# A change to a kernel

A Trainium2 kernel in raw Bass. Each change is traced through the code before it is run; then its result is given, and at the end why.

## The inputs

From the reference program:

~~~python
kernel_name = 'mk_decoder_postln_d1_seqx_r8_83a17e'
~~~

The reference program's inputs, by name, type and shape:

~~~text
x: float32 [16, 128, 128]
ctx_1024: float32 [16, 128, 128]
L0_attn_Wq: float32 [128, 128]
L0_attn_Wk: float32 [128, 128]
L0_attn_Wv: float32 [128, 128]
L0_attn_Wb: float32 [128, 4]
L0_attn_wq_conv: float32 [128, 4]
L0_attn_wk_conv: float32 [128, 4]
L0_attn_wv_conv: float32 [128, 4]
L0_attn_fir_long: float32 [4, 32, 64]
L0_attn_fir_short: float32 [4, 32, 5]
L0_attn_Wg1: float32 [144, 128]
L0_attn_bg1: float32 [128]
L0_attn_Wg2: float32 [128, 4]
L0_attn_bg2: float32 [4]
L0_attn_logit_temp: float32 [1]
L0_attn_conv_res_logit: float32 [4]
L0_attn_Wres: float32 [128, 4]
L0_attn_bres: float32 [4]
L0_attn_Wog1: float32 [136, 64]
L0_attn_bog1: float32 [64]
L0_attn_Wog2: float32 [64, 1]
L0_attn_bog2: float32 [1]
L0_attn_norm_w: float32 [32]
L0_attn_Wo: float32 [128, 128]
L0_xattn_Wq: float32 [128, 128]
L0_xattn_Wk: float32 [128, 128]
L0_xattn_Wv: float32 [128, 128]
L0_ffn_Wg: float32 [128, 8]
L0_ffn_W1: float32 [8, 128, 256]
L0_ffn_b1: float32 [8, 256]
L0_ffn_W2: float32 [8, 256, 128]
L0_ffn_b2: float32 [8, 128]
~~~

## The kernel

This version passes the check below. Parts that the changes do not touch are left out, as marked.

~~~python
from contextlib import ExitStack
import concourse.bass as bass
from concourse import mybir
F32 = mybir.dt.float32
I32 = mybir.dt.int32
ALU = mybir.AluOpType
ACT = mybir.ActivationFunctionType
AX = mybir.AxisListType
B, L, D = 16, 128, 128
H, DH = 4, 32
G = 4
NG = B // G
# ... lines 13 to 18 left out
NQKV = 3 * D
TAPS = 4
# ... lines 21 to 32 left out
RB = {}
_at = 0
for _name, _n in (("gate_bias", 2 * H), ("bg2", 4), ("temp", 1), ("static", H), ("bog2", 1)):
    RB[_name] = (_at, _at + _n)
    _at += _n
RB_N = _at
CB = {}
_at = 0
for _name, _n in (("bg1", 1), ("bog1", 1), ("norm", 1), ("short", SHORT), ("b1", 2 * E)):
# ... lines 42 to 44 left out
def decoder_kernel(nc, x, ctx_in, wbundle, rbundle, cbundle, ws, wog2, taps_long, w1, w2, b2, tables, decay,
                   blocks_dram, inverse_dram, out):
    stack = ExitStack()
    with stack:
# ... lines 49 to 53 left out
        rb = sb("rb", [128, RB_N])
# ... lines 55 to 67 left out
        wtap = sb("wtap", [128, TAPS, NQKV])
        diag_short = sb("diag_short", [128, SHORT, 128])
        wo_n = sb("wo_n", [128, D])
        temp = sb("temp", [128, 8])
        bg2_t = sb("bg2_t", [128, G, 4])
        static_g = sb("static_g", [128, H])
        half_bog2 = sb("half_bog2", [128, 1])
        def w_of(name):
            a, b = WB[name]
            return wb[:, a:b]
        def r_of(name):
            a, b = RB[name]
            return rb[:, a:b]
        def c_of(name, i=0):
            a, _ = CB[name]
            return cb[:, a + i:a + i + 1]
# ... lines 84 to 130 left out
        xa = over3(G, D)
        xt = over3(G, D)
        xa_c = over3(G, L)
        c_g = over3(G, D)
# ... lines 135 to 177 left out
        w_in = sem("w_in")
# ... lines 179 to 185 left out
        xa_in = sem("xa_in")
        xt_in = sem("xt_in")
        ctx_loaded = sem("ctx_loaded")
# ... lines 189 to 191 left out
        act_step = sem("act_step")
        names = ("ident_ready pool_const act_const dve_const "
                 "vrev_ps vrev_kept xt_ps xc_ready proj_ready proj_free silu_ready zsum_ready tanh_ready sq_ready k_ready kb_ready "
                 "vb_ready v_kept q_ps q_c kh_ps kh_cready kb_ps kb_c gram_ps gram_kept "
                 "solved fir_ps fir_c firt_ps fir_kept a_ps r_ready d_ps u_ready o_ps oc_ready ot_ps delta_ready "
# ... lines 197 to 213 left out
        def give_credits(eng, who):
            for n, k in CREDITS[who].items():
                eng.sem_inc(s[n], k)
        settled = {who: sem("settled_" + who) for who in ("act", "dve")}
        def settle(eng, who):
            eng.sem_inc(settled[who], 1)
        block = stack.enter_context(nc.Block())
        EARLY_LOADS, LATE_LOADS = 4, 8
        CW = 16
        CHUNKS = D // CW
        @block.sync
        def _(sp):
            sp.sem_inc(stored, 16)
            def every_partition(source, a, n):
                return bass.AP(tensor=source.tensor, offset=a, ap=[[0, 128], [1, n]])
            sp.dma_start(x_g[:, :, :], x[0:G].rearrange("b t c -> t b c")).then_inc(x_in, 16)
            for dst, source in ((wb[:, :], wbundle),
                                (rb[:, :], every_partition(rbundle, 0, RB_N)),
                                (wtap[:, :, :].rearrange("p t n -> p (t n)"),
                                 every_partition(rbundle, RB_N, TAPS * NQKV)),
                                (cb[:, :], cbundle)):
                sp.dma_start(dst, source).then_inc(w_in, 16)
            for dst, source in ((ws_sb[:, :], ws), (wog2_sb[:, :], wog2),
                                (tab[:, :, :], tables), (decay_sb[:, :], decay), (b2_sb[:, :], b2),
                                (w1_sb[:, :, :], w1.rearrange("e d h -> d e h")),
                                (w2_sb[:, :, 0, :], w2[:, 0:128, :].rearrange("e h d -> h e d")),
                                (w2_sb[:, :, 1, :], w2[:, 128:256, :].rearrange("e h d -> h e d"))):
                sp.dma_start(dst, source).then_inc(w_late, 16)
            with sp.Fori(1, NG) as g:
                sp.wait_ge(s["xt_ps"], g)
                sp.dma_start(x_g[:, :, :], x[bass.ds(g * G, G)].rearrange("b t c -> t b c")).then_inc(x_in, 16)
            for g in range(NG):
                sp.wait_ge(s["gram_kept"], 2 * H * (g + 1) + credit["gram_kept"])
                for n in range(NC):
                    rows = slice(CH * n, CH * n + CH)
                    sp.dma_start(blocks_dram[GP * g:GP * g + GP, n].rearrange("r j i -> j r i"),
                                 as_t[rows, GP * g:GP * g + GP, 0, rows]).then_inc(blocks_out, 16)
            sp.wait_ge(blocks_out, 16 * NG * NC)
            sp.wait_ge(s["v_kept"], NG + credit["v_kept"])
            sp.wait_ge(s["vb_ready"], NG + credit["vb_ready"])
# ... lines 254 to 259 stand in the diff
            sp.wait_ge(inverse_out, 16)
# ... lines 261 to 270 stand in the diff
            def load_x(g):
                sp.wait_ge(s["x1_ready"], g + credit["x1_ready"])
                sp.dma_start(xa, x[bass.ds(g * G, G)].rearrange("b t c -> t b c")).then_inc(xa_in, 16)
            def load_ctx(g):
                sp.wait_ge(s["ct_ps"], g)
                sp.dma_start(c_g, ctx_in[bass.ds(g * G, G)].rearrange("b t c -> t b c")).then_inc(ctx_loaded, 16)
            def store(g):
                sp.wait_ge(s["fin_ready"], g + 1 + credit["fin_ready"])
                sp.dma_start(out[bass.ds(g * G, G)].rearrange("b t c -> t b c"), fin).then_inc(stored, 16)
            load_ctx(1)
            load_xt(1)
            load_x(1)
            with sp.Fori(2, NG) as g:
                load_xt(g)
                load_ctx(g)
                load_x(g)
                store(g - 2)
            store(NG - 2)
            store(NG - 1)
            sp.wait_ge(stored, 16 * (NG + 1))
        @block.gpsimd
        def _(pool):
            give_credits(pool, "pool")
            pool.memset(ident[:, :], 0.0).then_inc(pool_step, 1)
            pool.memset(masks[:, :, :], 1.0).then_inc(pool_step, 1)
            pool.memset(tie[:, :, :, :], 1.0).then_inc(pool_step, 1)
            pool.memset(xc_pad[:, :, :], 0.0).then_inc(pool_step, 1)
            pool.memset(vc_pad[:, :, :], 0.0).then_inc(pool_step, 1)
            pool.memset(kh_c[:, :, :, :], 0.0).then_inc(pool_step, 1)
            pool.memset(inv[:, :, :, :], 0.0).then_inc(pool_step, 1)
            for k, scale in enumerate((1 / D, 1 / (H * DH * DH), 1 / D, 1 / H)):
                pool.memset(stat_scale[:, :].rearrange("p (a k) -> p a k", k=4)[:, :, k], scale).then_inc(pool_step, 1)
            pool.memset(flip[:, :], 0.0).then_inc(pool_step, 1)
            pool.wait_ge(pool_step, 12)
            pool.affine_select(out=flip[:, :], in_=flip[:, :], compare_op=ALU.not_equal, fill=1.0, base=1 - L,
                               pattern=[[1, 128]], channel_multiplier=1).then_inc(pool_step, 1)
            pool.affine_select(out=ident[:, :], in_=ident[:, :], compare_op=ALU.not_equal, fill=1.0, base=0,
                               pattern=[[-1, 128]], channel_multiplier=1).then_inc(s["ident_ready"], 1)
            pool.affine_select(out=masks[:, 0, :], in_=masks[:, 0, :], compare_op=ALU.is_gt, fill=0.0, base=0,
                               pattern=[[1, L]], channel_multiplier=-1).then_inc(s["pool_const"], 1)
            pool.affine_select(out=masks[:, 1, :], in_=masks[:, 1, :], compare_op=ALU.is_ge, fill=0.0, base=0,
# ... lines 312 to 332 left out
        def _(pe):
# ... lines 334 to 344 left out
            def project(g, b):
# ... lines 346 to 348 left out
                for k in range(TAPS):
                    first = PAD - TAPS + 1 + k
                    pe.matmul(pr[:, 0:NQKV], xc_pad[:, b, first:first + L], wtap[:, k, :],
                              start=(k == 0), stop=(k == TAPS - 1))
                pe.matmul(pr[:, NQKV:NQKV + 2 * H], xc_pad[:, b, PAD:PAD + L], w_of("gates"),
# ... lines 354 to 364 left out
                pe.wait_ge(s["vrev_kept"], g + 1)
                transposes(3, kh_g).then_inc(s["kh_ps"], 1)
                pe.wait_ge(s["kb_ready"], g + 1)
                pe.wait_ge(s["q_c"], g + 1)
                transposes(0, kb_g).then_inc(s["kb_ps"], 1)
            def products(g, r):
                pe.wait_ge(s["kb_c"], g + 1 + credit["kb_c"])
                pe.wait_ge(s["kh_cready"], g + 1)
                for h in range(H):
                    pe.wait_ge(s["gram_kept"], g * 2 * H + r * H + h + 1 - H + credit["gram_kept"])
                    for b in (2 * r, 2 * r + 1):
                        last = pe.matmul(ps[4 + h][:, (b % 2) * 2 * L:(b % 2 + 1) * 2 * L], kh_c[:, h, b, :],
                                         kq_c[:, b, :, :].rearrange("p k t -> p (k t)"), start=True, stop=True)
                    last.then_inc(s["gram_ps"], 1)
            def project_step(g, more):
                project(g, 0)
                keys_transposed(g - 1)
                project(g, 1)
                project(g, 2)
                products(g - 1, 0)
                project(g, 3)
                products(g - 1, 1)
                if more:
                    x_transposed(g + 1)
                q_transposed(g, more)
                v_reversed(g)
            x_transposed(0)
            pe.wait_ge(s["dve_const"], 1)
            pe.wait_ge(w_in, 16 * EARLY_LOADS)
            for b in range(G):
                project(0, b)
            x_transposed(1)
            q_transposed(0, True)
            v_reversed(0)
            with pe.Fori(1, NG - 1) as g:
                project_step(g, True)
            project_step(NG - 1, False)
            keys_transposed(NG - 1)
            for r in range(2):
                products(NG - 1, r)
            pe.wait_ge(s["v_kept"], NG + credit["v_kept"])
# ... lines 406 to 411 stand in the diff
                        pe.wait_ge(s["vc_ready"], g - 1)
                    transposes(g % 2, src[:, g * G:g * G + G, 3, :]).then_inc(s["vt_ps"], 1)
                if g:
                    pe.wait_ge(s["vc_ready"], g)
                    if g >= 3:
                        pe.wait_ge(s["short_ready"], g - 2)
                    for b in range(G):
                        for k in range(SHORT):
                            last = pe.matmul(bank(2 + (g - 1) % 2)[:, b, :], v_columns[(g - 1) % 2][:, b, k:k + L],
                                             diag_short[:, k, :], start=(k == 0), stop=(k == SHORT - 1))
                    last.then_inc(s["short_ps"], 1)
            for k in range(CHUNKS + 1):
                if k < CHUNKS:
                    pe.wait_ge(toep_in[k % 2], 16 * (k // 2 + 1))
                    if k < 2:
                        pe.wait_ge(s["vc_ready"], NG)
                    else:
                        pe.wait_ge(s["fir_c"], k - 1)
                    for c in range(CW):
                        last = pe.matmul(ps[k % 2][c % 4 * 32:c % 4 * 32 + B, c // 4 * L:(c // 4 + 1) * L],
                                         src[:, :, 2, k * CW + c],
                                         toep[:, k % 2, c, :], start=True, stop=True)
                    last.then_inc(s["fir_ps"], 1)
                if k:
                    pe.wait_ge(s["fir_c"], k)
                    if k < 3:
                        pe.wait_ge(s["short_ready"], NG)
                    else:
                        pe.wait_ge(s["fir_kept"], k - 2)
                    transposes(2 + (k - 1) % 2, fir_c[:, (k - 1) % 2, :, :]).then_inc(s["firt_ps"], 1)
            def xat(g):
                pe.wait_ge(xt_in, 16 * (g + 1))
                pe.wait_ge(s["onc_ready"], g + credit["onc_ready"])
                transposes(0, xt).then_inc(s["xat_ps"], 1)
            def source_gate(g):
                pe.wait_ge(s["xac_ready"], g + 1)
                pe.wait_ge(s["x1_ready"], g + credit["x1_ready"])
                pe.matmul(ps[1][:, :], w_of("g1"), xa_c.rearrange("p b t -> p (b t)"), start=True, stop=False)
                pe.wait_ge(s["st_ready"], g + 1)
                transposes(0, st, 32).then_inc(s["st_ps"], 1)
                pe.wait_ge(s["stc_ready"], g + 1)
                pe.matmul(ps[1][:, :], ws_sb[:, 0:D], st_c, start=False, stop=True).then_inc(s["h1_ps"], 1)
            def source_logits(g):
                pe.wait_ge(s["h1_ready"], g + 1)
                for b in range(G):
                    last = pe.matmul(ps[0][:, b * 4:b * 4 + 4], h1[:, b * L:(b + 1) * L], w_of("g2"),
                                     start=True, stop=True)
                last.then_inc(s["logit_ps"], 1)
                pe.matmul(ps[1][0:64, :], w_of("og1"), xa_c.rearrange("p b t -> p (b t)"), start=True, stop=False)
# ... lines 461 to 474 left out
            def wo(g):
                pe.wait_ge(s["onc_ready"], g + 1 + credit["onc_ready"])
                for b in range(G):
                    last = pe.matmul(bank(1)[:, b, :], on_c[:, b, :], wo_n[:, :], start=True, stop=True)
                last.then_inc(s["wo_ps"], 1)
            def ct(g):
                pe.wait_ge(ctx_loaded, 16 * (g + 1))
                pe.wait_ge(s["x2_ready"], g + credit["x2_ready"])
                transposes(2, c_g).then_inc(s["ct_ps"], 1)
            def values(g):
                pe.wait_ge(s["cc_ready"], g + 1)
                for b in range(G):
                    last = pe.matmul(bank(2)[:, b, :], c_c[:, b, :], w_of("xv"), start=True, stop=True)
                last.then_inc(s["vh_ps"], 1)
            def keys(g):
                pe.wait_ge(s["vh_ready"], g + 1)
                pe.wait_ge(s["sum_started"], g + credit["sum_started"])
                pe.matmul(ps[2][:, :], w_of("xk"), c_c.rearrange("p b t -> p (b t)"), start=True, stop=True)
                pe.matmul(ps[3][:, :], w_of("xkr"), c_c.rearrange("p b t -> p (b t)"),
# ... lines 494 to 498 left out
            def queries(g):
                pe.wait_ge(s["x1c_ready"], g + 1)
                pe.matmul(ps[2][:, :], w_of("xq"), x1_c.rearrange("p b t -> p (b t)"), start=True, stop=True)
                pe.matmul(ps[3][:, :], w_of("xqr"), x1_c.rearrange("p b t -> p (b t)"),
# ... lines 503 to 516 left out
            def route(g):
                pe.wait_ge(s["x2c_ready"], g + 1)
                for b in range(G):
                    last = pe.matmul(ps[3][:, b * E:(b + 1) * E], x2_c[:, b, :], w_of("route"), start=True, stop=True)
# ... lines 521 to 543 left out
            pe.wait_ge(s["fir_kept"], CHUNKS)
# ... lines 545 to 628 left out
                hidden(p, 2)
                values(g)
                result(p, 1)
                output_gate(g)
                hidden(p, 3)
                keys(g)
                output_z(g)
                result(p, 2)
                hidden(p, 4)
                result(p, 3)
                ont(g)
                hidden(p, 5)
                wo(g)
                result(p, 4)
                hidden(p, 6)
            step(1, False)
            with pe.Fori(2, NG) as g:
                step(g, True)
            p, q = NG - 1, NG - 2
            x1t(p)
            queries(p)
            result(q, 5)
            hidden(q, 7)
            scores(p)
            result(q, 6)
            attend(p)
            result(q, 7)
            x2t(p)
            route(p)
            hidden(p, 0)
            hidden(p, 1)
            result(p, 0)
            second_biases(p)
            for e in range(2, E):
                hidden(p, e)
                result(p, e - 1)
            result(p, E - 1)
        @block.scalar
        def _(act):
            give_credits(act, "act")
            def toeplitz(k):
# ... lines 670 to 688 stand in the diff
                act.wait_ge(s["proj_ready"], G * g + credit["proj_ready"])
                act.activation(xc_pad[:, :, PAD:], bank(0), ACT.Copy).then_inc(s["xc_ready"], 1)
            def activate(g, b):
                act.wait_ge(s["vb_ready"], g + credit["vb_ready"])
                act.wait_ge(s["v_kept"], g + credit["v_kept"])
                act.wait_ge(s["q_ps"], g + credit["q_ps"])
                act.wait_ge(s["proj_ready"], g * G + b + 1 + credit["proj_ready"])
                pr = ps[1 + b % 2]
                act.activation(qkv_g[:, b, :], pr[:, 0:NQKV], ACT.Silu).then_inc(s["silu_ready"], 1)
                act.activation(graw[:, b, :], pr[:, NQKV:NQKV + 2 * H], ACT.Copy).then_inc(s["proj_free"], 1)
            def square_qk(g):
                act.wait_ge(s["silu_ready"], (g + 1) * G)
                act.wait_ge(s["k_ready"], g)
                act.activation(sq_g[:, 0:2 * G, :].rearrange("p (b k) c -> p b (k c)", b=G), qkv_g[:, :, 0:2 * D],
                               ACT.Square).then_inc(s["sq_ready"], 1)
            def gate_tanh(g):
                act.wait_ge(s["zsum_ready"], g + 1)
                act.activation(gtmp[:, :, :], graw[:, :, :], ACT.Tanh, scale=0.5).then_inc(s["tanh_ready"], 1)
            def keep_q_v(g):
                act.wait_ge(s["q_ps"], g + 1 + credit["q_ps"])
                act.wait_ge(s["gram_ps"], g * 2 * H + credit["gram_ps"])
                act.activation(kq_c[:, :, 1, :], bank(0), ACT.Copy).then_inc(s["q_c"], 1)
                act.wait_ge(s["vrev_ps"], g + 1)
                settle(act, "act")
                act.activation(src[:, bass.ds(g * G, G), 2, :], bank(3), ACT.Copy).then_inc(s["vrev_kept"], 1)
            def keep_keys(g):
                act.wait_ge(s["kh_ps"], g + 1 + credit["kh_ps"])
                for h in range(H):
                    rows = slice(DH * h, DH * h + DH)
                    last = act.activation(kh_c[rows, h, :, :], ps[3][rows, :].rearrange("p (b t) -> p b t", b=G),
                                          ACT.Copy)
                last.then_inc(s["kh_cready"], 1)
                act.wait_ge(s["kb_ps"], g + 1 + credit["kb_ps"])
                act.activation(kq_c[:, :, 0, :], bank(0), ACT.Copy).then_inc(s["kb_c"], 1)
            def project_step(g, more):
                activate(g, 0)
                keep_keys(g - 1)
                for b in range(1, G):
                    activate(g, b)
                square_qk(g)
                if more:
                    xc_columns(g + 1)
                gate_tanh(g)
                keep_q_v(g)
# ... lines 733 to 738 stand in the diff
            xc_columns(1)
            gate_tanh(0)
            keep_q_v(0)
            with act.Fori(1, NG - 1) as g:
                project_step(g, True)
            project_step(NG - 1, False)
            keep_keys(NG - 1)
            def x_columns(g):
                act.wait_ge(s["xat_ps"], g + 1)
                act.wait_ge(s["z_ps"], g + credit["z_ps"])
                act.activation(xa_c, bank(0), ACT.Copy).then_inc(s["xac_ready"], 1)
            def source_gate(g):
                act.wait_ge(s["st_ps"], g + 1 + credit["st_ps"])
                act.activation(st_c, ps[0][0:32, :], ACT.Copy).then_inc(s["stc_ready"], 1)
                act.wait_ge(s["h1_ps"], g + 1)
                act.activation(h1, ps[1][:, :], ACT.Gelu, bias=c_of("bg1")).then_inc(s["h1_ready"], 1)
            def source_exp(g):
                act.wait_ge(s["lmax_ready"], g + 1)
                act.activation(pe4, lg, ACT.Exp).then_inc(s["exp_ready"], 1)
            def square_mixture(g):
                act.wait_ge(s["o_ready"], g + 1)
                act.activation(sq_g[:, 0:G, :], o_g, ACT.Square).then_inc(s["osq_ready"], 1)
            def output_gate(g):
                act.wait_ge(s["st2_ps"], g + 1 + credit["st2_ps"])
                act.activation(st2_c, ps[0][0:32, :], ACT.Copy).then_inc(s["st2c_ready"], 1)
                act.wait_ge(s["h2_ps"], g + 1)
                act.activation(h2, ps[1][0:64, :], ACT.Gelu, bias=cb[0:64, CB["bog1"][0]:CB["bog1"][1]]
                               ).then_inc(s["h2_ready"], 1)
            def output_tanh(g):
                act.wait_ge(s["z_ps"], g + 1 + credit["z_ps"])
                act.activation(og, ps[0][:, 0:G], ACT.Tanh, scale=0.5, bias=half_bog2[:, :]).then_inc(s["og_tanh"], 1)
            def on_columns(g):
                act.wait_ge(s["ont_ps"], g + 1)
                act.activation(on_c, bank(0), ACT.Copy).then_inc(s["onc_ready"], 1)
            def ctx_columns(g):
                act.wait_ge(s["ct_ps"], g + 1)
                act.activation(c_c, bank(2), ACT.Copy).then_inc(s["cc_ready"], 1)
            def keep_values(g):
                act.wait_ge(s["vh_ps"], g + 1)
                act.activation(vh, bank(2), ACT.Copy).then_inc(s["vh_ready"], 1)
            def x1_columns(g):
                act.wait_ge(s["x1t_ps"], g + 1)
                act.activation(x1_c, bank(2), ACT.Copy).then_inc(s["x1c_ready"], 1)
            def x2_columns(g):
                act.wait_ge(s["x2t_ps"], g + 1)
                act.activation(x2_c, bank(3), ACT.Copy).then_inc(s["x2c_ready"], 1)
            def route_exp(g):
                act.wait_ge(s["rmax_ready"], g + 1)
                act.activation(score, ex, ACT.Exp).then_inc(s["rexp_ready"], 1)
            def score_columns(g):
                act.wait_ge(s["scoret_ps"], g + 1)
                act.activation(sct, ps[3][0:E, :], ACT.Copy).then_inc(s["scoret_ready"], 1)
            def hidden(g, e):
                for half in range(2):
                    act.wait_ge(s["hid_ps"], g * 2 * E + 2 * e + half + 1)
                    if half == 0:
                        act.wait_ge(s["y_ps"], g * E + e - 1 + credit["y_ps"])
                    act.activation(hid[:, e % 2, half, :], ps[4 + half][:, :], ACT.Relu,
                                   bias=c_of("b1", 2 * e + half)).then_inc(s["hid_ready"], 1)
            act.wait_ge(s["v_kept"], NG + credit["v_kept"])
            act.wait_ge(s["k_ready"], NG)
            act.activation(sq_g[:, :, :], src[:, :, 3, :], ACT.Square).then_inc(s["ssq_ready"], 1)
            for g in range(NG + 1):
                if g < NG:
                    act.wait_ge(s["vt_ps"], g + 1)
                    if g >= 2:
                        act.wait_ge(s["short_ps"], g - 1)
                    act.activation(v_columns[g % 2][:, :, PAD:], bank(g % 2), ACT.Copy).then_inc(s["vc_ready"], 1)
                if g:
                    act.wait_ge(s["short_ps"], g)
                    act.activation(src[:, g * G - G:g * G, 0, :], bank(2 + (g - 1) % 2), ACT.Copy
                                   ).then_inc(s["short_ready"], 1)
            act.wait_ge(s["short_ready"], NG)
            act.wait_ge(s["sums_ready"], 1)
            act.activation(sq_g[:, :, :], src[:, :, 0, :], ACT.Square).then_inc(s["ssq_ready"], 1)
            for k in range(CHUNKS + 1):
                if k < CHUNKS:
                    act.wait_ge(s["fir_ps"], k + 1)
                    if k + 2 < CHUNKS:
                        toeplitz(k + 2)
                    if k >= 2:
                        act.wait_ge(s["firt_ps"], k - 1)
                    act.activation(fir_c[:, k % 2, :, :], bank(k % 2), ACT.Copy).then_inc(s["fir_c"], 1)
                if k:
                    act.wait_ge(s["firt_ps"], k)
                    act.activation(src[:, :, 1, (k - 1) * CW:k * CW].rearrange("p b c -> p c b"),
                                   bank(2 + (k - 1) % 2, CW)[:, :, 0:B], ACT.Copy).then_inc(s["fir_kept"], 1)
# ... lines 826 to 831 stand in the diff
            for n in range(NC):
                rows = slice(CH * n, CH * n + CH)
                for g in range(NG):
                    at = n * NG + g
                    act.wait_ge(s["d_ps"], at + 1)
                    act.activation(u[rows, GP * g:GP * g + GP, :],
                                   ps[6 + at % 2][rows, :].rearrange("p (r d) -> p r d", r=GP), ACT.Copy
                                   ).then_inc(s["u_ready"], 1)
            act.wait_ge(s["sums_ready"], 3)
            for g in range(NG + 1):
                if g < NG:
                    act.wait_ge(s["o_ps"], g + 1)
                    act.activation(o_c[:, g, :, :], bank(4 + g % 2), ACT.Copy).then_inc(s["oc_ready"], 1)
                if not g:
                    continue
                act.wait_ge(s["delta_ready"], g)
                rows = slice(g * G - G, g * G)
                act.activation(sq_g[:, rows, :], src[:, rows, 2, :], ACT.Square).then_inc(s["ssq_ready"], 1)
            source_gate(0)
            source_exp(0)
            square_mixture(0)
            output_gate(0)
            output_tanh(0)
            on_columns(0)
            def step(g, experts_left):
                p, q = g - 1, g - 2
                x1_columns(p)
                x_columns(g)
                source_gate(g)
                if experts_left:
                    hidden(q, 7)
                source_exp(g)
                x2_columns(p)
                route_exp(p)
                square_mixture(g)
                hidden(p, 0)
                hidden(p, 1)
                score_columns(p)
                ctx_columns(g)
                hidden(p, 2)
                keep_values(g)
                output_gate(g)
                hidden(p, 3)
                output_tanh(g)
                hidden(p, 4)
                on_columns(g)
                hidden(p, 5)
                hidden(p, 6)
            step(1, False)
            with act.Fori(2, NG) as g:
                step(g, True)
            p, q = NG - 1, NG - 2
            x1_columns(p)
            hidden(q, 7)
            x2_columns(p)
            route_exp(p)
            hidden(p, 0)
            hidden(p, 1)
            score_columns(p)
            for e in range(2, E):
                hidden(p, e)
        @block.vector
        def _(dve):
            give_credits(dve, "dve")
            base = [0, 0]
            def own(ins):
                base[1] += 1
                ins.then_inc(dve_step, 1)
                dve.wait_ge(dve_step, base[0] + base[1])
            def rsqrt(y, a, n):
                t = nt1[:, 0:n]
                own(dve.tensor_scalar(y.bitcast(I32), a.bitcast(I32), -0.5, RSQRT_GUESS, ALU.mult, ALU.add))
                for i in range(3):
                    own(dve.tensor_tensor(out=t, in0=y, in1=y, op=ALU.mult))
                    own(dve.scalar_tensor_tensor(out=t, in0=t, scalar=-0.5, in1=a, op0=ALU.mult, op1=ALU.mult))
                    own(dve.scalar_tensor_tensor(out=y, in0=t, scalar=1.5, in1=y, op0=ALU.add, op1=ALU.mult))
            def wide(a, m):
                return a.unsqueeze(len(a.shape)).broadcast_to(list(a.shape) + [m])
            def mid(a, m):
                return a.unsqueeze(1).broadcast_to([a.shape[0], m, a.shape[1]])
# ... lines 912 to 929 stand in the diff
                dve.tensor_tensor(out=gtmp[:, :, :], in0=graw[:, :, :], in1=mid(r_of("gate_bias"), G),
                                  op=ALU.add).then_inc(s["zsum_ready"], 1)
            def norms(g):
                seqs = bass.ds(g * G, G)
                dve.wait_ge(s["sq_ready"], g + 1)
                own(dve.tensor_reduce(out=ss_g[:, :, :].rearrange("p b h -> p (b h)"),
                                      in_=sq_g[:, 0:2 * G, :].rearrange("p k (h d) -> p (k h) d", h=H),
                                      axis=AX.X, op=ALU.add))
                own(dve.tensor_scalar(ss_g[:, :, :], ss_g[:, :, :], 1e-6, None, ALU.add))
                rsqrt(rn_g[:, :, :].rearrange("p b h -> p (b h)"), ss_g[:, :, :].rearrange("p b h -> p (b h)"),
                      G * 2 * H)
                dve.wait_ge(s["kh_ps"], g + credit["kh_ps"])
                dve.tensor_tensor(out=kh_g[:, :, :].rearrange("p b (h d) -> p b h d", h=H),
                                  in0=qkv_g[:, :, D:2 * D].rearrange("p b (h d) -> p b h d", h=H),
                                  in1=wide(rn_g[:, :, H:2 * H], DH), op=ALU.mult).then_inc(s["k_ready"], 1)
                dve.wait_ge(s["tanh_ready"], g + 1)
                own(dve.tensor_scalar(gates[:, seqs, :], gtmp[:, :, :], 0.5, 0.5, ALU.mult, ALU.add))
                dve.wait_ge(s["k_ready"], g + 1)
                dve.wait_ge(s["kb_ps"], g + credit["kb_ps"])
                dve.tensor_tensor(out=kb_g[:, :, :].rearrange("p b (h d) -> p b h d", h=H),
                                  in0=kh_g[:, :, :].rearrange("p b (h d) -> p b h d", h=H),
                                  in1=wide(gates[:, seqs, 0:H], DH), op=ALU.mult).then_inc(s["kb_ready"], 1)
                dve.tensor_copy(rq[:, seqs, :], rn_g[:, :, 0:H])
                dve.tensor_tensor(out=vb[:, :, :].rearrange("p (b h) d -> p b h d", h=H)[:, seqs, :, :],
                                  in0=qkv_g[:, :, 2 * D:3 * D].rearrange("p b (h d) -> p b h d", h=H),
                                  in1=wide(gates[:, seqs, 0:H], DH), op=ALU.mult).then_inc(s["vb_ready"], 1)
            def mask_products(g, r):
                rows_of = as_t[:, :, :, :].rearrange("p (b h) k t -> p b h (k t)", h=H)
                for h in range(H):
                    dve.wait_ge(s["gram_ps"], g * 2 * H + r * H + h + 1 + credit["gram_ps"])
                    dve.tensor_tensor(out=rows_of[:, bass.ds(g * G + 2 * r, 2), h, :], in0=bank(4 + h, 2),
                                      in1=mid(masks[:, :, :].rearrange("p k t -> p (k t)"), 2),
                                      op=ALU.mult).then_inc(s["gram_kept"], 1)
            gate_sums(0)
            norms(0)
            PROJ_STEPS = 13
            start = base[1]
            with dve.Fori(1, NG) as g:
                base[0], base[1] = start + (g - 1) * PROJ_STEPS, 0
                mask_products(g - 1, 0)
                gate_sums(g)
# ... lines 971 to 1026 left out
            def source_moments(k):
                head_moments(lambda i: st_all[:, :, 4 * k + i], B)
                own(dve.tensor_tensor(out=st_all[:, :, 4 * k:4 * k + 4], in0=st_all[:, :, 4 * k:4 * k + 4],
                                      in1=mid(stat_scale[:, 0:4], B), op=ALU.mult))
                dve.sem_inc(s["stats_ready"], 1)
            def source_logits(g):
                dve.wait_ge(s["logit_ps"], g + 1)
                own(dve.scalar_tensor_tensor(out=lg, in0=ps[0][:, 0:16].rearrange("p (b k) -> p b k", b=G),
                                             scalar=temp[:, 4:5], in1=bg2_t[:, :, :], op0=ALU.mult, op1=ALU.add))
                own(dve.tensor_reduce(out=red, in_=lg, axis=AX.X, op=ALU.max))
                dve.tensor_tensor(out=lg, in0=lg, in1=wide(red, 4), op=ALU.subtract).then_inc(s["lmax_ready"], 1)
            def source_weights(g):
# ... lines 1039 to 1041 left out
                own(dve.reciprocal(red, red))
# ... lines 1043 to 1045 left out
                own(dve.reciprocal(red, red))
                own(dve.tensor_tensor(out=pw, in0=pw, in1=wide(red, 4), op=ALU.mult))
                own(dve.tensor_tensor(out=w0, in0=gates[:, seqs, H:2 * H], in1=mid(static_g[:, :], G), op=ALU.mult))
# ... lines 1049 to 1062 left out
            def mixture_stats(g):
# ... lines 1064 to 1068 left out
                dve.tensor_tensor(out=st2[:, :, 0:4], in0=st2[:, :, 0:4], in1=mid(stat_scale[:, 0:4], G),
# ... lines 1070 to 1082 left out
            def x1_norm(g):
                dve.wait_ge(s["wo_ps"], g + 1)
                dve.wait_ge(xa_in, 16 * (g + 1))
                own(dve.tensor_tensor(out=y_g, in0=bank(1), in1=xa, op=ALU.add))
                layernorm(y_g, x1, "x1_ready")
            def rotate_keys(g):
                dve.wait_ge(s["k_rot_ps"], g + 1)
                own(dve.tensor_tensor(out=kt, in0=bank(3), in1=mid(tab[:, 3, :], G), op=ALU.mult))
                own(dve.tensor_tensor(out=kr, in0=bank(2), in1=mid(tab[:, 2, :], G), op=ALU.mult))
                dve.tensor_tensor(out=kr, in0=kr, in1=kt, op=ALU.add).then_inc(s["kr_ready"], 1)
            def rotate_queries(g):
                dve.wait_ge(s["qx_ps"], g + 1)
                own(dve.tensor_tensor(out=qt, in0=bank(3), in1=mid(tab[:, 1, :], G), op=ALU.mult))
                own(dve.tensor_tensor(out=qr, in0=bank(2), in1=mid(tab[:, 0, :], G), op=ALU.mult))
                dve.tensor_tensor(out=qr, in0=qr, in1=qt, op=ALU.add).then_inc(s["qr_ready"], 1)
            def decay_scores(g):
                dve.wait_ge(s["sc_ps"], g + 1)
                dve.tensor_tensor(out=sc_t, in0=bank(3), in1=mid(decay_sb[:, :], G), op=ALU.mult
# ... lines 1101 to 1112 left out
            def choose(g):
# ... lines 1114 to 1124 left out
                own(dve.reciprocal(red, red))
                dve.tensor_tensor(out=score, in0=ex, in1=wide(red, E), op=ALU.mult).then_inc(s["score_ready"], 1)
            def start_sum(g):
                dve.wait_ge(s["x2_ready"], g + 1 + credit["x2_ready"])
                dve.wait_ge(s["binit_ps"], g + 1)
                dve.wait_ge(s["fin_ready"], g + credit["fin_ready"])
                own(dve.tensor_tensor(out=acc, in0=bank(3), in1=x2, op=ALU.add))
                dve.sem_inc(s["sum_started"], 1)
                dve.wait_ge(s["score_ready"], g + 1)
            def add(g, e):
                dve.wait_ge(s["y_ps"], g * E + e + 1 + credit["y_ps"])
                for b in range(G):
                    last = dve.scalar_tensor_tensor(out=acc[:, b, :], in0=bank(6 + e % 2)[:, b, :],
                                                    scalar=score[:, b, e:e + 1], in1=acc[:, b, :],
                                                    op0=ALU.mult, op1=ALU.add)
                last.then_inc(s["y_added"], 1)
                dve.wait_ge(s["y_added"], g * E + e + 1 + credit["y_added"])
            def finish(g):
                dve.wait_ge(stored, 16 * (g + 1))
                layernorm(acc, fin, "fin_ready")
            source_sums(3, 0, B, 1)
            dve.sem_inc(s["sums_ready"], 1)
            source_moments(3)
            dve.wait_ge(blocks_in, 16)
            for j in range(CH - 1):
                n = CH - 1 - j
                p = prod[:, 0:2 * (j + 1) * n].rearrange("p (a c i) -> p a c i", a=2, c=j + 1)
                own(dve.tensor_tensor(out=p, in0=blk[:, :, j, j + 1:].unsqueeze(2).broadcast_to([128, 2, j + 1, n]),
                                      in1=wide(inv[:, :, 0:j + 1, j], n), op=ALU.mult))
                own(dve.tensor_tensor(out=inv[:, :, 0:j + 1, j + 1:], in0=inv[:, :, 0:j + 1, j + 1:], in1=p,
                                      op=ALU.subtract))
            dve.sem_inc(s["solved"], 1)
            source_sums(0, 0, B, 2)
            dve.sem_inc(s["sums_ready"], 1)
            source_moments(0)
            source_sums(1, 0, B, 3)
            dve.sem_inc(s["sums_ready"], 1)
            rotate_keys(0)
            for n in range(1, NC):
                rows = slice(CH * n, CH * n + CH)
                for g in range(NG):
                    dve.wait_ge(s["a_ps"], (n - 1) * NG + g + 1)
                    pairs = vb[rows, GP * g:GP * g + GP, :]
                    dve.tensor_tensor(out=pairs, in0=pairs,
# ... lines 1169 to 1174 stand in the diff
                dve.tensor_tensor(out=src[:, g * G:g * G + G, 2, :].rearrange("p b (h d) -> p b h d", h=H),
                                  in0=ps[6 + g % 2][:, :].rearrange("p (b h d) -> p b h d", b=G, h=H),
                                  in1=wide(rq[:, g * G:g * G + G, :], DH), op=ALU.mult
                                  ).then_inc(s["delta_ready"], 1)
                if g:
                    source_sums(2, g * G - G, g * G, 3 + g)
            source_sums(2, B - G, B, 3 + NG)
            source_moments(2)
            dve.wait_ge(pool_step, 15)
            dve.wait_ge(w_late, 16 * LATE_LOADS)
            source_logits(0)
            source_weights(0)
            mixture(0)
            mixture_stats(0)
            gated(0)
            x1_norm(0)
            def step(g, experts_left):
                p, q = g - 1, g - 2
                if experts_left:
                    add(q, 4)
                rotate_queries(p)
                if experts_left:
                    add(q, 5)
                source_logits(g)
                decay_scores(p)
                source_weights(g)
                if experts_left:
                    add(q, 6)
                x2_norm(p)
                if experts_left:
                    add(q, 7)
                mixture(g)
                route_max(p)
                choose(p)
                mixture_stats(g)
                if experts_left:
                    finish(q)
                start_sum(p)
                add(p, 0)
                add(p, 1)
                rotate_keys(g)
# ... lines 1216 to 1242 left out
def xpos_tables():
# ... lines 1244 to 1247 left out
    scale = scale_vec[None, :] ** (pos / np.float32(512.0))[:, None]
# ... lines 1249 to 1252 left out
    for sc in (scale.astype(np.float64), 1.0 / scale.astype(np.float64)):
# ... lines 1254 to 1259 left out
def kernel(**inputs):
# ... lines 1261 to 1271 left out
    rbundle = np.concatenate([np.zeros(H, np.float32), w["bres"], w["bg2"], w["logit_temp"],
                              w["conv_res_logit"], w["bog2"], taps.reshape(-1)])
# ... lines 1274 to 1282 left out
    arrays = {
        "x": a["x"], "ctx_in": a["ctx_1024"], "wbundle": wbundle, "rbundle": rbundle, "cbundle": cbundle, "ws": ws,
# ... lines 1285 to 1296 left out
~~~

## The check

Each version is built for the chip and then run in the instruction-level simulator with its race detector on. The run must end, and the outputs must be finite and agree with the reference within bounds. A version can fail by a data race, a semaphore race, a deadlock, NaN or inf, wrong values, a read of memory that it has not written, or a refusal by the build. The simulator fills memory that was never written with NaN and refuses most reads of bytes that still belong to an earlier tile. The race detector takes semaphore waits and drains, with what follows from them, as order. Queue order serves between TensorE's matmuls and transposes, except in the row-tile case below; on another engine it does not order a compute instruction's write after an earlier compute instruction's read, whatever the distance. It also counts as data races, when nothing orders them, two engines on one PSUM bank and 32-partition quadrant, reads included; two matmuls from different row tiles of one tiling mode into one bank and quadrant; and two Pool instructions in which different Q7 cores both read or both write the same 16 partitions, the cores being counted from each operand's start partition. A wait on an engine's compute instruction covers its earlier compute instructions. Most reads of SBUF or PSUM bytes last written under another tensor's name are refused, padding included.

## Change 1, to the kernel above

~~~diff
--- before.py
+++ after.py
@@ -254,6 +254,10 @@
             sp.dma_start(blk[:, :, :, :].rearrange("p a j i -> p (a j i)"),
                          blocks_dram.rearrange("r n j i -> (r n j i)").rearrange("(p m) -> p m", p=128)
                          ).then_inc(blocks_in, 16)
+            sp.wait_ge(s["fir_ps"], CHUNKS)
+            sp.dma_start(xt, x[0:G].rearrange("b t c -> t b c")).then_inc(xt_in, 16)
+            sp.dma_start(xa, x[0:G].rearrange("b t c -> t b c")).then_inc(xa_in, 16)
+            sp.dma_start(c_g, ctx_in[0:G].rearrange("b t c -> t b c")).then_inc(ctx_loaded, 16)
             sp.wait_ge(s["solved"], 1)
             sp.dma_start(inverse_dram.rearrange("r n j i -> (r n j i)").rearrange("(p m) -> p m", p=128),
                          inv[:, :, :, :].rearrange("p a j i -> p (a j i)")).then_inc(inverse_out, 16)
@@ -261,10 +265,6 @@
             for n in range(NC):
                 rows = slice(CH * n, CH * n + CH)
                 sp.dma_start(inv_t[rows, :, :], inverse_dram[:, n].rearrange("r j i -> j r i")).then_inc(inverse_in, 16)
-            sp.wait_ge(s["fir_ps"], CHUNKS)
-            sp.dma_start(xt, x[0:G].rearrange("b t c -> t b c")).then_inc(xt_in, 16)
-            sp.dma_start(xa, x[0:G].rearrange("b t c -> t b c")).then_inc(xa_in, 16)
-            sp.dma_start(c_g, ctx_in[0:G].rearrange("b t c -> t b c")).then_inc(ctx_loaded, 16)
             def load_xt(g):
                 sp.wait_ge(s["xat_ps"], g)
                 sp.dma_start(xt, x[bass.ds(g * G, G)].rearrange("b t c -> t b c")).then_inc(xt_in, 16)
@@ -406,6 +406,7 @@
             pe.wait_ge(s["kb_c"], NG + credit["kb_c"])
             pe.wait_ge(s["proj_free"], B + credit["proj_free"])
             pe.wait_ge(s["kh_cready"], NG)
+            pe.wait_ge(s["dve_const"], 2)
             for g in range(NG + 1):
                 if g < NG:
                     if g >= 2:
@@ -670,19 +671,6 @@
                 source = bass.AP(tensor=taps_long.tensor, offset=k * CW * (2 * L - 1),
                                  ap=[[1, 128], [2 * L - 1, CW], [1, L]])
                 act.dma_start(toep[:, k % 2, :, :], source).then_inc(toep_in[k % 2], 16)
-            toeplitz(0)
-            toeplitz(1)
-            act.wait_ge(w_in, 16 * EARLY_LOADS)
-            a0 = RB["temp"][0]
-            act.activation(temp[:, 0:1], rb[:, a0:a0 + 1], ACT.Abs).then_inc(act_step, 1)
-            act.wait_ge(act_step, 1)
-            act.activation(temp[:, 1:2], temp[:, 0:1], ACT.Exp, scale=-1.0).then_inc(act_step, 1)
-            act.wait_ge(act_step, 2)
-            act.activation(temp[:, 2:3], temp[:, 1:2], ACT.Ln, bias=1.0).then_inc(act_step, 1)
-            act.activation(static_g[:, :], r_of("static"), ACT.Tanh, scale=0.5).then_inc(act_step, 1)
-            act.activation(half_bog2[:, :], r_of("bog2"), ACT.Copy, scale=0.5).then_inc(act_step, 1)
-            act.wait_ge(act_step, 5)
-            act.sem_inc(s["act_const"], 1)
             act.wait_ge(pool_step, 13)
             def xc_columns(g):
                 act.wait_ge(s["xt_ps"], g + 1)
@@ -733,6 +721,8 @@
             xc_columns(0)
             for b in range(G):
                 activate(0, b)
+            toeplitz(0)
+            toeplitz(1)
             act.wait_ge(s["silu_ready"], G)
             act.activation(sq_g[:, 0:2 * G, :].rearrange("p (b k) c -> p b (k c)", b=G), qkv_g[:, :, 0:2 * D],
                            ACT.Square).then_inc(s["sq_ready"], 1)
@@ -826,6 +816,16 @@
             ctx_columns(0)
             x_columns(0)
             keep_values(0)
+            a0 = RB["temp"][0]
+            act.activation(temp[:, 0:1], rb[:, a0:a0 + 1], ACT.Abs).then_inc(act_step, 1)
+            act.wait_ge(act_step, 1)
+            act.activation(temp[:, 1:2], temp[:, 0:1], ACT.Exp, scale=-1.0).then_inc(act_step, 1)
+            act.wait_ge(act_step, 2)
+            act.activation(temp[:, 2:3], temp[:, 1:2], ACT.Ln, bias=1.0).then_inc(act_step, 1)
+            act.activation(static_g[:, :], r_of("static"), ACT.Tanh, scale=0.5).then_inc(act_step, 1)
+            act.activation(half_bog2[:, :], r_of("bog2"), ACT.Copy, scale=0.5).then_inc(act_step, 1)
+            act.wait_ge(act_step, 5)
+            act.sem_inc(s["act_const"], 1)
             act.wait_ge(s["fir_kept"], CHUNKS)
             act.wait_ge(s["sums_ready"], 2)
             act.activation(sq_g[:, :, :], src[:, :, 1, :], ACT.Square).then_inc(s["ssq_ready"], 1)
@@ -912,18 +912,11 @@
             dve.wait_ge(w_in, 16 * EARLY_LOADS)
             dve.wait_ge(s["ident_ready"], 1)
             dve.tensor_tensor(out=wtap[:, :, :], in0=mid(w_of("qkv"), TAPS),
-                              in1=wtap[:, :, :], op=ALU.mult)
+                              in1=wtap[:, :, :], op=ALU.mult).then_inc(s["dve_const"], 1)
             for t in range(SHORT):
                 dve.tensor_scalar(diag_short[:, t, :], ident[:, :], c_of("short", t), None, ALU.mult)
-            dve.tensor_scalar(wo_n[:, :], w_of("o"), c_of("norm"), None, ALU.mult)
-            dve.wait_ge(s["act_const"], 1)
-            own(dve.tensor_scalar(static_g[:, :], static_g[:, :], 0.5, 0.5, ALU.mult, ALU.add))
-            a0 = RB["temp"][0]
-            own(dve.scalar_tensor_tensor(out=temp[:, 3:4], in0=rb[:, a0:a0 + 1], scalar=0.0, in1=temp[:, 2:3],
-                                         op0=ALU.max, op1=ALU.add))
-            own(dve.reciprocal(temp[:, 4:5], temp[:, 3:4]))
-            own(dve.tensor_scalar(bg2_t[:, :, :], mid(r_of("bg2"), G), temp[:, 4:5], None, ALU.mult))
-            dve.sem_inc(s["dve_const"], 1)
+            dve.tensor_scalar(wo_n[:, :], w_of("o"), c_of("norm"), None, ALU.mult
+                              ).then_inc(s["dve_const"], 1)
             dve.wait_ge(s["pool_const"], 5)
             def gate_sums(g):
                 dve.wait_ge(s["proj_free"], G * (g + 1) + credit["proj_free"])
@@ -1169,6 +1162,13 @@
                                       in1=ps[4 + ((n - 1) * NG + g) % 2][rows, :].rearrange("p (r d) -> p r d", r=GP),
                                       op=ALU.subtract).then_inc(s["r_ready"], 1)
             source_moments(1)
+            dve.wait_ge(s["act_const"], 1)
+            own(dve.tensor_scalar(static_g[:, :], static_g[:, :], 0.5, 0.5, ALU.mult, ALU.add))
+            a0 = RB["temp"][0]
+            own(dve.scalar_tensor_tensor(out=temp[:, 3:4], in0=rb[:, a0:a0 + 1], scalar=0.0, in1=temp[:, 2:3],
+                                         op0=ALU.max, op1=ALU.add))
+            own(dve.reciprocal(temp[:, 4:5], temp[:, 3:4]))
+            own(dve.tensor_scalar(bg2_t[:, :, :], mid(r_of("bg2"), G), temp[:, 4:5], None, ALU.mult))
             dve.wait_ge(s["fir_ps"], CHUNKS)
             for g in range(NG):
                 dve.wait_ge(s["ot_ps"], g + 1)
~~~

### Trace

1. Hunks in order.
 - SP: the first loads of `xt`, `xa` and `c_g`, with the wait `fir_ps >= CHUNKS`, move ahead of `solved`, the inverse store and the inverse loads.
 - PE: a new wait, `dve_const >= 2`, before the short convolution.
 - ACT: `toeplitz(0)`, `toeplitz(1)`, the `w_in` wait and the constant block leave the start.
 - ACT: the two `toeplitz` calls return after `activate(0, b)`.
 - ACT: the constants (`temp`, `static_g`, `half_bog2`, `act_step`, `act_const`) return after `keep_values(0)`.
 - DVE: `wtap` and `wo_n` each increment `dve_const`. Four `own` operations leave.
 - DVE: those four return after `source_moments(1)`, behind `act_const >= 1`.

2. Is `dve_const` still a correct guard? It reaches 1 on completion of the `wtap` product and 2 on `wo_n`, both on DVE in order. The first PE wait, `>= 1`, precedes `project(0, b)`, which reads `wtap`. The wait `>= 2` precedes the reads of `diag_short[:, k, :]`; the SHORT writes of that buffer stand before `wo_n`, and a wait on `wo_n` covers them. `wo(g)` reads `wo_n` much later. No printed projection matmul reads `diag_short` or `wo_n`.

3. Which order did ACT lose with `w_in >= 64`? Its constants read `rb`, written by DMA. Before them ACT now runs `activate(0, 0)`, which waits on `proj_ready`. PE issues those matmuls after `pe.wait_ge(w_in, 16 * EARLY_LOADS)`, so all four loads precede the ACT reads transitively. Biases from `cb` come later still.

4. Do the Toeplitz tiles arrive in time and in free memory? k=0 fills half 0, k=1 half 1. PE waits `toep_in[k % 2] >= 16` for each, and k=2 waits for 32 on half 0. `toeplitz(2)` is called at ACT's k=0 after `fir_ps >= 1`, as before. The two early DMAs are ahead of it on ACT; moving them later cannot overwrite an older user that the original early load did not already exclude. The top of the helper is unchanged.

5. Constants: Abs gives `act_step` 1, Exp 2, Ln/Tanh/Copy 3 to 5, then `act_const` 1. Ln reads `temp[:, 1:2]` after the wait for 2. DVE waits for `act_const` and then rewrites `static_g`, reads `temp[:, 2:3]`, writes `temp[:, 3:4]`, `temp[:, 4:5]` and `bg2_t`, each step through `own`. Their first printed readers, `source_logits(0)` and `source_weights(0)`, follow on DVE. `half_bog2` is read in `output_tanh(0)`, after ACT's wait for 5. Nothing is read unwritten.

6. Do the `own` counts move? `start = base[1]` is read after `norms(0)`, so it falls by 4 by itself. Inside the loop `PROJ_STEPS = 13` is unchanged, since no `own` in it changed: for g=1 the base is start, for g=2 start+13, for g=3 start+26. The four returned steps are straight-line. The base settings after the loop are left out.

7. Can DVE's wait for `act_const` close a cycle? ACT's block needs only its earlier `keep_values(0)`. DVE gets past `rotate_keys(0)`, whose PE producer `keys(0)` waits `vh_ready >= 1` from that same `keep_values(0)`. The block then lies on ACT before the u loop, which DVE's `a_ps` waits already rely on. No ACT instruction in the block waits on DVE.

8. Can SP's earlier wait on `fir_ps` close a cycle? The FIR matmuls need `toep_in` (ACT queue), `vc_ready`, `fir_c`, `short_ready` and `fir_kept`. ACT needs `sums_ready >= 1` first, which DVE gives before `blocks_in`; the blocks load is ahead of the new wait on SP anyway. None needs `solved`, `inverse_out` or `inverse_in`. The inverse store is merely delayed; 8 FIR chunks finish, then SP proceeds.

9. Do the early loads overwrite something live? They used to follow `solved` and `inverse_out`; now they, `xa_c`, `c_c` and `vh` may be written while DVE still solves with `blk`, `prod` and `inv`. `xa`, `xt` and `c_g` come from `over3`, whose backing lies in lines left out. Their own guard, `fir_ps >= CHUNKS`, travels with them and covers the projection and FIR readers. No printed line places them over `blk`, `prod` or `inv`, so the suspicion has no printed support, yet it cannot be fully closed.

10. PSUM: PE's order is untouched, and DVE's solve reads SBUF only, so earlier bank 0 to 3 work meets no new DVE access there.

11. No fault follows from the printed lines. The riskiest new access is the DMA into the overlaid `xt`, `xa` and `c_g` before `solved`, guarded by `sp.wait_ge(s["fir_ps"], CHUNKS)`. The forecast is a pass; a data race through the hidden overlay is the main alternative.

Verdict before the run: it passes the check (chance of passing: 70 in 100).

### Result

The version passed the check.

## Why change 1 passed

A near version failed with a data race:

~~~text
RaceCondition: Single-core race (core 0)
READ(wtap) without proper synchronization with prior op WRITE(wtap) which is DVE instruction #1, but this READ is only synchronized with DVE instructions through #0.
Prior Instruction I-2768 : DVE TensorTensor wait:S[ident_ready]>=1 out=[dt.float32@wtap_set:[[1536, 128], [1, 1536]]] in=[dt.float32@wb_set:[[1364, 128], [0, 4], [1, 384]], dt.float32@wtap_set:[[1536, 128], [1, 1536]]] op=AluOpType.mult 
[cut]
~~~

From that version to this one:

~~~diff
--- before.py
+++ after.py
@@ -407,4 +407,5 @@
             pe.wait_ge(s["proj_free"], B + credit["proj_free"])
             pe.wait_ge(s["kh_cready"], NG)
+            pe.wait_ge(s["dve_const"], 2)
             for g in range(NG + 1):
                 if g < NG:
@@ -912,9 +913,9 @@
             dve.wait_ge(s["ident_ready"], 1)
             dve.tensor_tensor(out=wtap[:, :, :], in0=mid(w_of("qkv"), TAPS),
-                              in1=wtap[:, :, :], op=ALU.mult)
+                              in1=wtap[:, :, :], op=ALU.mult).then_inc(s["dve_const"], 1)
             for t in range(SHORT):
                 dve.tensor_scalar(diag_short[:, t, :], ident[:, :], c_of("short", t), None, ALU.mult)
-            dve.tensor_scalar(wo_n[:, :], w_of("o"), c_of("norm"), None, ALU.mult)
-            dve.sem_inc(s["dve_const"], 1)
+            dve.tensor_scalar(wo_n[:, :], w_of("o"), c_of("norm"), None, ALU.mult
+                              ).then_inc(s["dve_const"], 1)
             dve.wait_ge(s["pool_const"], 5)
             def gate_sums(g):
~~~

The place most easily broken is the handoff of DVE's constants to PE. In the passing kernel before the change, `dve.sem_inc(s["dve_const"], 1)` came after `own(...)` steps, each of which waits on `dve_step`. Those waits, on later DVE instructions, covered the earlier `wtap` product. The change moves the `own` steps away.

The near version kept a bare `dve.sem_inc(s["dve_const"], 1)` right after the `wo_n` product. With no covering wait or drain before it, a separate increment on the queue says nothing of completion, so the reader of `wtap` had an order only through DVE instruction #0, while the write is #1. The message names WRITE(wtap) and cuts off the reader; likely it is PE's matmul with `wtap[:, k, :]`.

This version attaches `.then_inc(s["dve_const"], 1)` to the `wtap` product itself, so `pe.wait_ge(s["dve_const"], 1)` waits for its completion. The second increment rides on the `wo_n` product, and `pe.wait_ge(s["dve_const"], 2)` stands before the reads of `diag_short`; by the check's rule that wait covers DVE's earlier instructions, the `diag_short` writes included.

The deciding rule is in the PSUM page of the Trainium skill, which asks for the increment on the producing engine instruction, because a sequencer-only one can fire while work is in flight. The message shows the checker applying the same rule to DVE.

On a chip. No chip run of this version is shown, and a pass in the simulator leaves that open.

The trace in hindsight. The forecast was right. Step 2 decided it: both increments ride on completing instructions, and the value 2 covers `diag_short`. It did not say that the removed `own` waits had protected the old bare `sem_inc`, which is the point the near version exposes.

Step 8 holds: ACT's wait for `sums_ready` 2 comes after the FIR loop, so it does not hold back the FIR chunks.

Step 9 rested on the left-out backing of `over3`; the pass settles that doubt for the simulator. Steps 4 and 6 also leaned on left-out lines.

To carry over. When a change removes same-engine waits that stood before a bare `sem_inc`, check whether they were what made the increment mean completion, and whether each published write now has its increment on the producing instruction or on a later compute instruction of that engine.
